# Order of the projection units at the tail of an attention body, and the Vector engine's turn for the first tail tile

A Trainium2 kernel in raw Bass, reviewed for correctness before it was run.

## The reference

~~~python
import numpy as np
import jax
import jax.numpy as jnp
def _softmax(x, axis=-1):
    return jax.nn.softmax(x, axis=axis)
def _gelu(x):
    return jax.nn.gelu(x, approximate=True)
def _silu(x):
    return jax.nn.silu(x)
def _sigmoid(x):
    return jax.nn.sigmoid(x)
def _layernorm(x, axis=-1, eps=1e-05):
    m = jnp.mean(x, axis=axis, keepdims=True)
    v = jnp.var(x, axis=axis, keepdims=True)
    return (x - m) / jnp.sqrt(v + eps)
def _scatter_add(tgt, idx, src, axis=0):
    return tgt.at[idx].add(src)
def _segment_sum(src, seg, n):
    return jax.ops.segment_sum(src, seg, n)
kernel_name = 'mk_xattn_seq_d2_seqx_r4_7c990b'
def setup_inputs(seed: int=0):
    np.random.seed(seed)
    _w = jnp.asarray
    def _rec_inputs():
        import jax
        import jax.numpy as jnp
        _rk = jax.random.key(seed)
        x = -0.000125 + 0.9999 * jax.random.normal(jax.random.fold_in(_rk, 1), (8, 256, 512), jnp.float32)
        _lenS = 256 - jax.random.randint(jax.random.fold_in(_rk, 7), (8,), 0, max(1, 256 // 4) + 1, jnp.int32)
        _lenS2 = 256 - jax.random.randint(jax.random.fold_in(_rk, 8), (8,), 0, max(1, 256 // 4) + 1, jnp.int32)
        _ctx_2048P = jax.random.normal(jax.random.fold_in(_rk, 11), (8, 16, 512), jnp.float32)
        _ctx_2048c = jax.random.dirichlet(jax.random.fold_in(_rk, 511), 0.3 * jnp.ones((16,), jnp.float32), (8, 256))
        _ctx_2048t = jnp.einsum('bsk,bkd->bsd', _ctx_2048c, _ctx_2048P)
        _ctx_2048t = _ctx_2048t * jax.lax.rsqrt(jnp.mean(jnp.square(_ctx_2048t)) + 1e-12) * 0.953939
        ctx_2048 = -1.52775e-05 + 0.999936 * (_ctx_2048t + 0.3 * jax.random.normal(jax.random.fold_in(_rk, 611), (8, 256, 512), jnp.float32))
        return (x, ctx_2048)
    x, ctx_2048 = _rec_inputs()
    def _L0_xattn_setup():
        import jax, jax.numpy as jnp
        import numpy as np
        B, C, CI, N = (16, 256, 128, 512)
        EPS = 1e-05
        def _conv1x1(w, b, x):
            return jnp.einsum('oc,bcn->bon', w, x) + b[None, :, None]
        key = jax.random.key(seed)
        ks = jax.random.split(key, 14)
        s = 0.02
        return {'x': jax.random.normal(ks[0], (B, C, N), jnp.float32), 'x_2': jax.random.normal(ks[1], (B, C, N), jnp.float32), 'theta_w': jax.random.normal(ks[2], (CI, C), jnp.float32) * s, 'theta_b': jax.random.normal(ks[3], (CI,), jnp.float32) * s, 'phi_w': jax.random.normal(ks[4], (CI, C), jnp.float32) * s, 'phi_b': jax.random.normal(ks[5], (CI,), jnp.float32) * s, 'g_w': jax.random.normal(ks[6], (CI, C), jnp.float32) * s, 'g_b': jax.random.normal(ks[7], (CI,), jnp.float32) * s, 'w_w': jax.random.normal(ks[8], (C, CI), jnp.float32) * s, 'w_b': jax.random.normal(ks[9], (C,), jnp.float32) * s, 'bn_gamma': jax.random.normal(ks[10], (C,), jnp.float32), 'bn_beta': jax.random.normal(ks[11], (C,), jnp.float32), 'bn_mean': jax.random.normal(ks[12], (C,), jnp.float32), 'bn_var': jax.random.uniform(ks[13], (C,), jnp.float32, 0.5, 1.5)}
    _L0_xattn_all = _L0_xattn_setup()
    _L0_xattn_in = {k: v for k, v in _L0_xattn_all.items() if k in ('theta_w', 'theta_b', 'phi_w', 'phi_b', 'g_w', 'g_b', 'w_w', 'w_b', 'bn_gamma', 'bn_beta', 'bn_mean', 'bn_var')}
    del _L0_xattn_all
    def _L1_xattn_setup():
        import jax, jax.numpy as jnp
        import numpy as np
        B, Q, S1, S2 = (4, 64, 512, 512)
        D, H, K, F = (512, 16, 128, 2048)
        LN_EPS = 1e-05
        def _layer_norm(x, scale, offset):
            mu = jnp.mean(x, axis=-1, keepdims=True)
            var = jnp.var(x, axis=-1, keepdims=True)
            return (x - mu) * jax.lax.rsqrt(var + LN_EPS) * scale + offset
        def _cross_attention(q_in, kv_in, wq, bq, wk, bk, wv, bv, wo, bo, bias_k, bias_v):
            b, q_len, _ = q_in.shape
            t = kv_in.shape[1]
            qh = (q_in @ wq + bq).reshape(b, q_len, H, K)
            kh = (kv_in @ wk + bk).reshape(b, t, H, K)
            vh = (kv_in @ wv + bv).reshape(b, t, H, K)
            kh = jnp.concatenate([kh, jnp.broadcast_to(bias_k, (b, 1, H, K))], axis=1)
            vh = jnp.concatenate([vh, jnp.broadcast_to(bias_v, (b, 1, H, K))], axis=1)
            scale = jnp.sqrt(jnp.asarray(K, q_in.dtype))
            logits = jnp.einsum('bqhk,bthk->bhqt', qh, kh) / scale
            weights = jax.nn.softmax(logits, axis=-1)
            ctx = jnp.einsum('bhqt,bthk->bqhk', weights, vh).reshape(b, q_len, H * K)
            return ctx @ wo + bo
        def _forward(x, xf_1, xf_2, ln1_scale, ln1_offset, wq1, bq1, wk1, bk1, wv1, bv1, wo1, bo1, bias_k1, bias_v1, ln2_scale, ln2_offset, wq2, bq2, wk2, bk2, wv2, bv2, wo2, bo2, bias_k2, bias_v2, ln_mlp_scale, ln_mlp_offset, w_fc1, b_fc1, w_fc2, b_fc2):
            res = x
            h = _layer_norm(x, ln1_scale, ln1_offset)
            x = res + _cross_attention(h, xf_1, wq1, bq1, wk1, bk1, wv1, bv1, wo1, bo1, bias_k1, bias_v1)
            res = x
            h = _layer_norm(x, ln2_scale, ln2_offset)
            x = res + _cross_attention(h, xf_2, wq2, bq2, wk2, bk2, wv2, bv2, wo2, bo2, bias_k2, bias_v2)
            h = _layer_norm(x, ln_mlp_scale, ln_mlp_offset)
            h = jax.nn.gelu(h @ w_fc1 + b_fc1, approximate=False) @ w_fc2 + b_fc2
            return x + h
        key = jax.random.key(seed)
        ks = iter(jax.random.split(key, 64))
        def rn(shape, s=0.02):
            return jax.random.normal(next(ks), shape, jnp.float32) * s
        inp = {'x': rn((B, Q, D), 1.0), 'xf_1': rn((B, S1, D), 1.0), 'xf_2': rn((B, S2, D), 1.0)}
        for i in (1, 2):
            inp[f'ln{i}_scale'] = jnp.ones((D,), jnp.float32)
            inp[f'ln{i}_offset'] = jnp.zeros((D,), jnp.float32)
            inp[f'wq{i}'] = rn((D, H * K))
            inp[f'bq{i}'] = jnp.zeros((H * K,), jnp.float32)
            inp[f'wk{i}'] = rn((D, H * K))
            inp[f'bk{i}'] = jnp.zeros((H * K,), jnp.float32)
            inp[f'wv{i}'] = rn((D, H * K))
            inp[f'bv{i}'] = jnp.zeros((H * K,), jnp.float32)
            inp[f'wo{i}'] = rn((H * K, D))
            inp[f'bo{i}'] = jnp.zeros((D,), jnp.float32)
            inp[f'bias_k{i}'] = rn((1, 1, H, K))
            inp[f'bias_v{i}'] = rn((1, 1, H, K))
        inp['ln_mlp_scale'] = jnp.ones((D,), jnp.float32)
        inp['ln_mlp_offset'] = jnp.zeros((D,), jnp.float32)
        inp['w_fc1'] = rn((D, F))
        inp['b_fc1'] = jnp.zeros((F,), jnp.float32)
        inp['w_fc2'] = rn((F, D))
        inp['b_fc2'] = jnp.zeros((D,), jnp.float32)
        return inp
    _L1_xattn_all = _L1_xattn_setup()
    _L1_xattn_in = {k: v for k, v in _L1_xattn_all.items() if k in ('ln1_scale', 'ln1_offset', 'wq1', 'bq1', 'wk1', 'bk1', 'wv1', 'bv1', 'wo1', 'bo1', 'bias_k1', 'bias_v1', 'ln2_scale', 'ln2_offset', 'wq2', 'bq2', 'wk2', 'bk2', 'wv2', 'bv2', 'wo2', 'bo2', 'bias_k2', 'bias_v2', 'ln_mlp_scale', 'ln_mlp_offset', 'w_fc1', 'b_fc1', 'w_fc2', 'b_fc2')}
    del _L1_xattn_all
    return {'x': x, 'ctx_2048': ctx_2048, 'L0_xattn_theta_w': _L0_xattn_in['theta_w'], 'L0_xattn_theta_b': _L0_xattn_in['theta_b'], 'L0_xattn_phi_w': _L0_xattn_in['phi_w'], 'L0_xattn_phi_b': _L0_xattn_in['phi_b'], 'L0_xattn_g_w': _L0_xattn_in['g_w'], 'L0_xattn_g_b': _L0_xattn_in['g_b'], 'L0_xattn_w_w': _L0_xattn_in['w_w'], 'L0_xattn_w_b': _L0_xattn_in['w_b'], 'L0_xattn_bn_gamma': _L0_xattn_in['bn_gamma'], 'L0_xattn_bn_beta': _L0_xattn_in['bn_beta'], 'L0_xattn_bn_mean': _L0_xattn_in['bn_mean'], 'L0_xattn_bn_var': _L0_xattn_in['bn_var'], 'L1_xattn_ln1_scale': _L1_xattn_in['ln1_scale'], 'L1_xattn_ln1_offset': _L1_xattn_in['ln1_offset'], 'L1_xattn_wq1': _L1_xattn_in['wq1'], 'L1_xattn_bq1': _L1_xattn_in['bq1'], 'L1_xattn_wk1': _L1_xattn_in['wk1'], 'L1_xattn_bk1': _L1_xattn_in['bk1'], 'L1_xattn_wv1': _L1_xattn_in['wv1'], 'L1_xattn_bv1': _L1_xattn_in['bv1'], 'L1_xattn_wo1': _L1_xattn_in['wo1'], 'L1_xattn_bo1': _L1_xattn_in['bo1'], 'L1_xattn_bias_k1': _L1_xattn_in['bias_k1'], 'L1_xattn_bias_v1': _L1_xattn_in['bias_v1'], 'L1_xattn_ln2_scale': _L1_xattn_in['ln2_scale'], 'L1_xattn_ln2_offset': _L1_xattn_in['ln2_offset'], 'L1_xattn_wq2': _L1_xattn_in['wq2'], 'L1_xattn_bq2': _L1_xattn_in['bq2'], 'L1_xattn_wk2': _L1_xattn_in['wk2'], 'L1_xattn_bk2': _L1_xattn_in['bk2'], 'L1_xattn_wv2': _L1_xattn_in['wv2'], 'L1_xattn_bv2': _L1_xattn_in['bv2'], 'L1_xattn_wo2': _L1_xattn_in['wo2'], 'L1_xattn_bo2': _L1_xattn_in['bo2'], 'L1_xattn_bias_k2': _L1_xattn_in['bias_k2'], 'L1_xattn_bias_v2': _L1_xattn_in['bias_v2'], 'L1_xattn_ln_mlp_scale': _L1_xattn_in['ln_mlp_scale'], 'L1_xattn_ln_mlp_offset': _L1_xattn_in['ln_mlp_offset'], 'L1_xattn_w_fc1': _L1_xattn_in['w_fc1'], 'L1_xattn_b_fc1': _L1_xattn_in['b_fc1'], 'L1_xattn_w_fc2': _L1_xattn_in['w_fc2'], 'L1_xattn_b_fc2': _L1_xattn_in['b_fc2']}
def reference(x, ctx_2048, L0_xattn_theta_w, L0_xattn_theta_b, L0_xattn_phi_w, L0_xattn_phi_b, L0_xattn_g_w, L0_xattn_g_b, L0_xattn_w_w, L0_xattn_w_b, L0_xattn_bn_gamma, L0_xattn_bn_beta, L0_xattn_bn_mean, L0_xattn_bn_var, L1_xattn_ln1_scale, L1_xattn_ln1_offset, L1_xattn_wq1, L1_xattn_bq1, L1_xattn_wk1, L1_xattn_bk1, L1_xattn_wv1, L1_xattn_bv1, L1_xattn_wo1, L1_xattn_bo1, L1_xattn_bias_k1, L1_xattn_bias_v1, L1_xattn_ln2_scale, L1_xattn_ln2_offset, L1_xattn_wq2, L1_xattn_bq2, L1_xattn_wk2, L1_xattn_bk2, L1_xattn_wv2, L1_xattn_bv2, L1_xattn_wo2, L1_xattn_bo2, L1_xattn_bias_k2, L1_xattn_bias_v2, L1_xattn_ln_mlp_scale, L1_xattn_ln_mlp_offset, L1_xattn_w_fc1, L1_xattn_b_fc1, L1_xattn_w_fc2, L1_xattn_b_fc2):
    import jax
    import jax.numpy as jnp
    def _L0_xattn_ref(x, x_2, theta_w, theta_b, phi_w, phi_b, g_w, g_b, w_w, w_b, bn_gamma, bn_beta, bn_mean, bn_var):
        import jax, jax.numpy as jnp
        import numpy as np
        B, C, CI, N = (16, 256, 128, 512)
        EPS = 1e-05
        def _conv1x1(w, b, x):
            return jnp.einsum('oc,bcn->bon', w, x) + b[None, :, None]
        g_x = _conv1x1(g_w, g_b, x_2).transpose(0, 2, 1)
        theta_x = _conv1x1(theta_w, theta_b, x).transpose(0, 2, 1)
        phi_x = _conv1x1(phi_w, phi_b, x_2)
        W = jnp.einsum('bnc,bcm->bnm', theta_x, phi_x) / phi_x.shape[-1]
        y = jnp.einsum('bnm,bmc->bnc', W, g_x).transpose(0, 2, 1)
        wy = _conv1x1(w_w, w_b, y)
        inv_std = jax.lax.rsqrt(bn_var + EPS)
        wy = bn_gamma[None, :, None] * (wy - bn_mean[None, :, None]) * inv_std[None, :, None] + bn_beta[None, :, None]
        return wy + x
    def _L1_xattn_ref(x, xf_1, xf_2, ln1_scale, ln1_offset, wq1, bq1, wk1, bk1, wv1, bv1, wo1, bo1, bias_k1, bias_v1, ln2_scale, ln2_offset, wq2, bq2, wk2, bk2, wv2, bv2, wo2, bo2, bias_k2, bias_v2, ln_mlp_scale, ln_mlp_offset, w_fc1, b_fc1, w_fc2, b_fc2):
        import jax, jax.numpy as jnp
        import numpy as np
        B, Q, S1, S2 = (4, 64, 512, 512)
        D, H, K, F = (512, 16, 128, 2048)
        LN_EPS = 1e-05
        def _layer_norm(x, scale, offset):
            mu = jnp.mean(x, axis=-1, keepdims=True)
            var = jnp.var(x, axis=-1, keepdims=True)
            return (x - mu) * jax.lax.rsqrt(var + LN_EPS) * scale + offset
        def _cross_attention(q_in, kv_in, wq, bq, wk, bk, wv, bv, wo, bo, bias_k, bias_v):
            b, q_len, _ = q_in.shape
            t = kv_in.shape[1]
            qh = (q_in @ wq + bq).reshape(b, q_len, H, K)
            kh = (kv_in @ wk + bk).reshape(b, t, H, K)
            vh = (kv_in @ wv + bv).reshape(b, t, H, K)
            kh = jnp.concatenate([kh, jnp.broadcast_to(bias_k, (b, 1, H, K))], axis=1)
            vh = jnp.concatenate([vh, jnp.broadcast_to(bias_v, (b, 1, H, K))], axis=1)
            scale = jnp.sqrt(jnp.asarray(K, q_in.dtype))
            logits = jnp.einsum('bqhk,bthk->bhqt', qh, kh) / scale
            weights = jax.nn.softmax(logits, axis=-1)
            ctx = jnp.einsum('bhqt,bthk->bqhk', weights, vh).reshape(b, q_len, H * K)
            return ctx @ wo + bo
        def _forward(x, xf_1, xf_2, ln1_scale, ln1_offset, wq1, bq1, wk1, bk1, wv1, bv1, wo1, bo1, bias_k1, bias_v1, ln2_scale, ln2_offset, wq2, bq2, wk2, bk2, wv2, bv2, wo2, bo2, bias_k2, bias_v2, ln_mlp_scale, ln_mlp_offset, w_fc1, b_fc1, w_fc2, b_fc2):
            res = x
            h = _layer_norm(x, ln1_scale, ln1_offset)
            x = res + _cross_attention(h, xf_1, wq1, bq1, wk1, bk1, wv1, bv1, wo1, bo1, bias_k1, bias_v1)
            res = x
            h = _layer_norm(x, ln2_scale, ln2_offset)
            x = res + _cross_attention(h, xf_2, wq2, bq2, wk2, bk2, wv2, bv2, wo2, bo2, bias_k2, bias_v2)
            h = _layer_norm(x, ln_mlp_scale, ln_mlp_offset)
            h = jax.nn.gelu(h @ w_fc1 + b_fc1, approximate=False) @ w_fc2 + b_fc2
            return x + h
        return _forward(x, xf_1, xf_2, ln1_scale, ln1_offset, wq1, bq1, wk1, bk1, wv1, bv1, wo1, bo1, bias_k1, bias_v1, ln2_scale, ln2_offset, wq2, bq2, wk2, bk2, wv2, bv2, wo2, bo2, bias_k2, bias_v2, ln_mlp_scale, ln_mlp_offset, w_fc1, b_fc1, w_fc2, b_fc2)
    x = _L0_xattn_ref(x, ctx_2048, L0_xattn_theta_w, L0_xattn_theta_b, L0_xattn_phi_w, L0_xattn_phi_b, L0_xattn_g_w, L0_xattn_g_b, L0_xattn_w_w, L0_xattn_w_b, L0_xattn_bn_gamma, L0_xattn_bn_beta, L0_xattn_bn_mean, L0_xattn_bn_var)
    x = _L1_xattn_ref(x, ctx_2048, ctx_2048, L1_xattn_ln1_scale, L1_xattn_ln1_offset, L1_xattn_wq1, L1_xattn_bq1, L1_xattn_wk1, L1_xattn_bk1, L1_xattn_wv1, L1_xattn_bv1, L1_xattn_wo1, L1_xattn_bo1, L1_xattn_bias_k1, L1_xattn_bias_v1, L1_xattn_ln2_scale, L1_xattn_ln2_offset, L1_xattn_wq2, L1_xattn_bq2, L1_xattn_wk2, L1_xattn_bk2, L1_xattn_wv2, L1_xattn_bv2, L1_xattn_wo2, L1_xattn_bo2, L1_xattn_bias_k2, L1_xattn_bias_v2, L1_xattn_ln_mlp_scale, L1_xattn_ln_mlp_offset, L1_xattn_w_fc1, L1_xattn_b_fc1, L1_xattn_w_fc2, L1_xattn_b_fc2)
    return x
_drawn_inputs = setup_inputs
def setup_inputs(seed=0):
    import zlib
    import numpy as np
    out = dict(_drawn_inputs(seed))
    spreads = {'L1_xattn_ln1_scale': (1.0, 0.6),
     'L1_xattn_ln1_offset': (0.0, 0.8),
     'L1_xattn_bq1': (0.0, 0.8),
     'L1_xattn_bk1': (0.0, 2.0),
     'L1_xattn_bv1': (0.0, 0.36),
     'L1_xattn_bo1': (0.0, 0.312),
     'L1_xattn_ln2_scale': (1.0, 0.6),
     'L1_xattn_ln2_offset': (0.0, 0.8),
     'L1_xattn_bq2': (0.0, 0.8),
     'L1_xattn_bk2': (0.0, 2.0),
     'L1_xattn_bv2': (0.0, 0.394),
     'L1_xattn_bo2': (0.0, 0.365),
     'L1_xattn_ln_mlp_scale': (1.0, 0.6),
     'L1_xattn_ln_mlp_offset': (0.0, 0.579),
     'L1_xattn_b_fc1': (0.0, 0.279),
     'L1_xattn_b_fc2': (0.0, 0.345)}
    factors = {'L0_xattn_theta_w': 3.481,
     'L0_xattn_theta_b': 8.0,
     'L0_xattn_phi_w': 3.337,
     'L0_xattn_phi_b': 8.0,
     'L0_xattn_g_w': 3.532,
     'L0_xattn_g_b': 8.0,
     'L0_xattn_w_w': 3.275,
     'L0_xattn_w_b': 4.371,
     'L1_xattn_wq1': 6.414,
     'L1_xattn_wk1': 6.262,
     'L1_xattn_bias_k1': 64.0,
     'L1_xattn_bias_v1': 64.0,
     'L1_xattn_wq2': 6.411,
     'L1_xattn_wk2': 6.281,
     'L1_xattn_bias_k2': 64.0,
     'L1_xattn_bias_v2': 64.0}
    for name, (base, spread) in spreads.items():
        noise = np.random.default_rng([zlib.crc32(name.encode()), seed]).standard_normal(out[name].shape)
        drawn = base * np.exp(spread * noise) if base else spread * noise
        out[name] = jnp.asarray(drawn.astype(out[name].dtype))
    for name, factor in factors.items():
        out[name] = (out[name] * factor).astype(out[name].dtype)
    return out
~~~

## The kernel before

This version passed the check below.

Parts that the change does not touch are left out, as marked.

~~~python
from contextlib import ExitStack
import numpy as np
import concourse.bass as bass
from concourse import mybir
F32 = mybir.dt.float32
F32R = mybir.dt.float32r
ALU = mybir.AluOpType
ACT = mybir.ActivationFunctionType
AX = mybir.AxisListType
B, TOK, D = 8, 256, 512
CI = 128
H, K, F = 16, 128, 2048
P = 128
EPS = 1e-5
HALVES = 2
HB = B // HALVES
TILES = HB * TOK // P
CH = D // P
LAYERS = 2
BODIES = H // 2
MBODIES = F // 256
HBODIES = LAYERS * BODIES
STREAM = HBODIES + MBODIES
SCALE = float(1.0 / np.sqrt(np.float32(K)))
ITEMS = 8
RING = 4
CR4, CR2, CR1 = 4, 2, 1
FIRST, MIDDLE, LAST, FINAL = range(4)
UNITS_A = [("q", 0, 0), ("q", 0, 1), ("k", 1, 0), ("k", 1, 1), ("v", 1, 0), ("v", 1, 1), ("q", 1, 0), ("q", 1, 1),
           ("w", 0, 0), ("w", 0, 1), ("K", 0, 0), ("w", 0, 2), ("w", 0, 3), ("K", 0, 1), ("V", 0, 0), ("w", 1, 0),
           ("w", 1, 1), ("V", 0, 1), ("w", 1, 2), ("w", 1, 3)]
def units_of(kind):
    return [u for u in UNITS_A if kind != FINAL or u[0] not in "KV"]
def per_body(what, kind=MIDDLE):
    return sum(u[0] in what for u in units_of(kind))
def before(half, e, what):
    return half * ((HBODIES - 1) * per_body(what) + per_body(what, FINAL)) + e * per_body(what)
def nth(units, c, what):
    return sum(u[0] in what for u in units[:c + 1])
ALL, OPERANDS, VS = "qkvKVw", "qkvKV", "vV"
UNITS_M = {first: [("f", 0, 0), ("f", 0, 1)] + rest for first, rest in (
    (True, [("w", 0, t) for t in range(4)] + [("f", 1, 0), ("f", 1, 1)] + [("w", 1, t) for t in range(4)]),
    (False, [("f", 1, 0), ("f", 1, 1)] + [("w", p, t) for p in range(2) for t in range(4)]))}
MUNITS = 12
def steps(kind):
    units = units_of(kind)
    halves = [(c, s) for c in range(2, len(units)) for s in ((1,) if units[c][0] == "w" else (0, 1))
              if units[c][:2] != ("w", 1)]
    out = [("U", c, s) for c in (0, 1) for s in (0, 1)]
    def fill(n):
        for _ in range(n):
            out.append(("U", *halves.pop(0)))
    def tail(t):
        out.append(("U", units.index(("w", 1, t)), 1))
    early, late = ((3, 2, 2, 3, 3, 3, 0), 0) if kind == FINAL else ((3, 3, 3, 3, 3, 3, 2), 2)
    for j, n in enumerate(early):
        out.append(("L", j))
        if j == 0:
            fill(n)
            continue
        out.append(("T", j - 1))
        fill(min(n, 1))
        if (kind, j) == (FIRST, 1):
            out.append(("Z", 1))
        fill(min(n - 1, 1) if n else 0)
        out.append(("P", j - 1))
        fill(max(n - 2, 0))
    j = ITEMS - 1
    out += [("L", j), ("T", j - 1)]
    fill(late)
    if kind == FINAL:
        out.append(("Z", 0))
    out.append(("P", j - 1))
    if kind == LAST:
        out.append(("Z", 0))
    fill(late // 2)
    out.append(("T", j))
    tail(0)
    tail(1)
    out.append(("P", j))
    fill(late // 2)
    tail(2)
    tail(3)
    assert not halves
    return out
def norm_units(kind):
    after = steps(kind)
    after = after[[a[0] for a in after].index("Z"):]
    begun = [a[1] for a in after if a[0] == "U" and (a[2] == 0 or units_of(kind)[a[1]][0] == "w")]
    assert len({c % RING for c in begun[:CH]}) == CH
    return begun[:CH]
def item(j):
    return j // 4, (j % 4) // 2, j % 2
ZUNITS = 2 * CH + 7 * HB
TO_V, TO_A = ("cT", "pg"), ("th", "M", "y", "wy")
def l0_units():
    units = [("pg", 0, 0), ("pg", 0, 1), ("th", 0, 0)]
    turns = [("cT", p, c) for p in range(2) for c in range(CH)]
    for b in range(HB):
        nxt = b + 1 < HB
        units += [("M", b, 0), turns.pop(0)]
        units += [("pg", b + 1, 0), ("pg", b + 1, 1)] if nxt else []
        units += [("y", b, 0), turns.pop(0)]
        units += [("th", b + 1, 0)] if nxt else []
        units += [("wy", b, 0), ("wy", b, 1)]
    return units
L0 = l0_units()
assert len(L0) == ZUNITS and ZUNITS % RING == 0
def l0_taken(c, by):
    return sum(u[0] in by for u in L0[:c + 1])
def bass_xattn(nc, x_in, ctx_in, thw, thb, pgw, pgb, www, bncol, wa, wk, wv, wb, hcol, vrow,
               lncol, f1col, orow, out):
    ctx = ExitStack()
    with ctx:
        def sb(name, shape, dt=F32):
            return ctx.enter_context(nc.sbuf_tensor(name, [P, *shape], dt))
        def pair(name, shape):
            return sb(name + "_hi", shape, F32R), sb(name + "_lo", shape, F32R)
        def sem(name):
            return ctx.enter_context(nc.semaphore(name))
        def f(ap):
            return ap.bitcast(F32)
        def over(names_shapes, first, size):
            at, made = first, []
            for name, shape in names_shapes:
                made.append(nc.alloc_sbuf_tensor_at(name, [P, *shape], F32, offset=at))
                at += 4 * int(np.prod(shape))
            assert at <= first + size
            return made
        def next_address():
            return -(-nc.sbuf_base // 32) * 32
        x = sb("x", [TILES, D])
        hT = pair("hT", [CH, HB * TOK])
        cT = pair("cT", [CH, HB * TOK])
        wqs = pair("wqs", [CH, 256])
        wks = pair("wks", [CH, 256])
        wvs = pair("wvs", [CH, 256])
        wos = pair("wos", [2, D])
        raw_ok = sb("raw_ok", [CH, 256])
        raw_vq = sb("raw_vq", [CH, 256])
        z = sb("z", [4, D])
        aff = sb("aff", [2, 512])
        raw_vb = sb("raw_vb", [2, 256])
        vb = sb("vb", [256])
        PT = pair("PT", [2, 256])
        probs = sb("probs", [2, 2, 258])
        tmp = sb("tmp", [2, 512])
        ident = sb("ident", [P])
        hc = sb("hc", [4, 34])
        bkx = pair("bkx", [34])
        lnc = sb("lnc", [2, 3 * CH])
        f1c = sb("f1c", [F // P])
        thb_s = sb("thb_s", [1])
        brow = sb("brow", [D])
        bnc = sb("bnc", [5, 2])
        bns = sb("bns", [2, 2])
        bnt = sb("bnt", [3, 2])
        minus_half = sb("minus_half", [4])
        stats = sb("stats", [4, 6])
        mv = sb("mv", [4, 2])
        vpe = sb("vpe", [4])
        rstd = sb("rstd", [4])
        mx = sb("mx", [2, 2])
        nm = sb("nm", [2, 2])
        sums = sb("sums", [2, 2])
        rs = sb("rs", [2, 2])
        at = next_address()
        qT = pair("qT", [2, 512])
        wth, wpg, www_s, pgb_s = over([("wth", [2, CI]), ("wpg", [2, 2 * CI]), ("www_s", [TOK]),
                                       ("pgb_s", [2 * CI])], at, nc.sbuf_base - at)
        at = next_address()
        kT = pair("kT", [2, 2, 2, 258])
        v = pair("v", [2, 4, 256])
        x0, c0 = over([("x0", [TILES, D]), ("c0", [TILES, D])], at, nc.sbuf_base - at)
        at = next_address()
        oT = pair("oT", [2, 2, 512])
        pg, th, y, msb = over([("pg", [4, 256]), ("th", [D]), ("y", [D]), ("msb", [P])], at, nc.sbuf_base - at)
        U = ctx.enter_context(nc.psum_tensor("U", [P, RING, 512], F32))
        S = ctx.enter_context(nc.psum_tensor("S", [P, 2, 512], F32))
        T = ctx.enter_context(nc.psum_tensor("T", [P, 2, 256], F32))
        O = ctx.enter_context(nc.psum_tensor("O", [P, 512], F32))
# ... lines 182 to 194 left out
        brow_in, apart = sem("brow_in"), sem("apart")
        a_unit, a_free, a_hi, a_v32 = (sem("a_" + s) for s in ("unit", "free", "hi", "v32"))
        a_logit, a_T, a_pv = (sem("a_" + s) for s in ("logit", "T", "pv"))
        a_rawmax, a_max, a_exp, a_rcp, a_prob = (sem("a_" + s) for s in ("rawmax", "max", "exp", "rcp", "prob"))
# ... lines 199 to 217 left out
        def _(sp):
# ... lines 219 to 234 left out
            def weights(half, layer, g):
                e = layer * BODIES + g
                n = kept(sp, half * HBODIES + e)
                E = kept(sp, half * STREAM + e)
# ... lines 239 to 270 left out
        def _(pool):
# ... lines 272 to 275 left out
            pool.wait_ge(ident_zero, 2)
            pool.affine_select(out=ident[:], in_=ident[:], compare_op=ALU.not_equal, fill=1.0, base=0,
                               pattern=[[-1, P]], channel_multiplier=1).then_inc(ident_ready, 1)
            pool.wait_ge(bn_step, 1)
# ... lines 280 to 292 left out
            HI_HALF = 4 * HBODIES + 2 * MBODIES
# ... lines 294 to 301 left out
            def attention(half, layer, g, kind):
                e = layer * BODIES + g
                n = pool.snap(half * HBODIES + e)
                E = pool.snap(half * STREAM + e)
# ... lines 306 to 308 left out
                if kind == FIRST:
                    rsqrt(l, 1)
                ub = pool.snap(before(half, e, ALL))
                pool.wait_ge(a_unit, ub + CR1)
                pool.wait_ge(m_unit, half * (MUNITS * MBODIES) + CR1)
                halve(wos, raw_ok[:].rearrange("p (c a) n -> p c (a n)", c=2), "o", E * 16 + 16, hi0 + 1).then_inc(split["o"], 1)
                if kind == FIRST:
                    add_bias(l, 1)
                pool.wait_ge(a_unit, ub + units.index(("k", 1, 1)) + 1 + CR1)
                halve(wks, raw_ok, "k", n * 16 + 32, hi0 + 2).then_inc(split["k"], 1)
                pool.wait_ge(a_free, ub + units.index(("v", 1, 1)) + 1 + CR4)
                halve_v(n + 2, hi0 + 3).then_inc(split["v"], 1)
                pool.wait_ge(a_unit, ub + units.index(("q", 1, 1)) + 1 + CR1)
                halve(wqs, raw_vq, "q", E * 16 + 32, hi0 + 4).then_inc(split["q"], 1)
                if kind >= LAST:
                    rsqrt(l + 1, 0)
                    add_bias(l + 1, 0)
            def mlp(half, g, first):
                m = pool.snap(half * MBODIES + g)
                E = pool.snap(half * STREAM + g + HBODIES)
# ... lines 329 to 334 left out
                if first:
                    add_bias(half * 3 + 2, 1)
                pool.wait_ge(m_unit, m * MUNITS + UNITS_M[first].index(("f", 1, 1)) + 1 + CR1)
                halve(wqs, raw_vq, "q", E * 16 + 32, hi0 + 2).then_inc(split["q"], 1)
            with pool.Fori(0, HALVES) as half:
                rsqrt(half * 3, 0)
                add_bias(half * 3, 0)
                for layer in range(LAYERS):
                    attention(half, layer, 0, FIRST)
                    with pool.Fori(1, BODIES - 1) as g:
                        attention(half, layer, g, MIDDLE)
                    attention(half, layer, BODIES - 1, FINAL if layer == LAYERS - 1 else LAST)
                mlp(half, 0, True)
                with pool.Fori(1, MBODIES) as g:
                    mlp(half, g, False)
        @block.tensor
        def _(pe):
# ... lines 352 to 377 left out
            def l0(half):
                pe.wait_ge(m_free, half * (8 * MBODIES) + CR4)
                pe.wait_ge(l0_w, half * 64 + 64)
                seen = set()
                for c, (kind, b, part) in enumerate(L0):
# ... lines 383 to 405 left out
                    elif kind == "M":
                        pe.wait_ge(z_free_v, half * nv + l0_taken(L0.index(("pg", b, 1)), TO_V))
                        for ch in range(CH):
                            mm = pe.matmul(o[:, 0:P], pg[:, ch, 0:P], pg[:, ch, P:2 * P], start=ch == 0, stop=ch == CH - 1)
                    elif kind == "y":
                        pe.wait_ge(z_free_a, half * na + l0_taken(L0.index(("M", b, 0)), TO_A))
                        mm = pe.matmul(o, msb[:], th[:], start=True, stop=True)
                    else:
                        if part == 0:
                            pe.wait_ge(z_free_a, half * na + l0_taken(L0.index(("y", b, 0)), TO_A))
                        mm = pe.matmul(o, www_s[:, part * P:part * P + P], y[:], start=True, stop=True)
                    mm.then_inc(z_unit, 1)
# ... lines 418 to 432 left out
            def attention(half, layer, g, kind):
                e = layer * BODIES + g
                n = half * HBODIES + e
                units = units_of(kind)
                ub = pe.snap(before(half, e, ALL))
                jb = pe.snap(n * ITEMS)
                E = pe.snap(half * STREAM + e)
                l = half * 3 + layer
                if kind == FIRST:
                    pe.wait_ge(pro_free, half * 4 + 4)
                def unit(c, s, turned):
                    what, p, i = units[c]
                    if s == 0 or what == "w":
                        pe.wait_ge(a_free, ub + c - RING + 1 + CR4)
                        if turned is not None:
                            pe.wait_ge(ln_affine, turned)
                    if c == 0 and s == 0:
                        pe.wait_ge(split["q"], E + 1)
                        if kind == FIRST:
# ... lines 452 to 472 left out
                def logits(j):
                    p, h, b = item(j)
                    if b == 0:
                        pe.wait_ge(a_free, ub + units.index(("q", p, h)) + 1 + CR4)
                    pe.wait_ge(a_exp, jb + j + CR1)
                    for qt in range(2):
# ... lines 479 to 498 left out
                for what, *a in steps(kind):
# ... lines 500 to 507 left out
                    else:
                        p, ln, nxt = a[0], l if kind == FIRST else l + 1, norm_units(kind)
                        norm(ln, p, nxt, a_free, [ub + c - RING + 1 + CR4 for c in nxt])
                        turned = {c: ln * 8 + 4 * p + ch + 1 for ch, c in enumerate(nxt)}
            def mlp(half, g, first):
                m = half * MBODIES + g
                E = pe.snap(half * STREAM + g + HBODIES)
# ... lines 515 to 517 left out
                for c, (what, p, i) in enumerate(units):
                    if first and (what, p, i) == ("w", 0, 0):
                        norm_mlp(half, l, m)
                    if first and c in range(2, 6):
                        pe.wait_ge(ln_affine, l * 8 + 4 + c - 2 + 1)
                    b_what = (units[c - RING] if c >= RING else ("w", 1, c))[0]
                    if b_what == "w":
                        done = sum(u[0] == "w" for u in units[:c - RING + 1]) if c >= RING else c - 3
                        if not (first and c < 2):
                            pe.wait_ge(m_free, m * 8 + done + CR4)
                        else:
                            pe.wait_ge(a_free, before(half + 1, 0, ALL) - 3 + c + CR4)
                    else:
                        pe.wait_ge(m_gelu, m * 4 + sum(u[0] == "f" for u in units[:c - RING + 1]))
# ... lines 532 to 543 left out
            def norm_mlp(half, l, m):
                pe.wait_ge(ln_z, l * TILES + 8)
                for ch in range(CH):
                    if ch < 2:
                        pe.wait_ge(a_free, before(half + 1, 0, ALL) - 1 + ch + CR4)
                    else:
                        pe.wait_ge(m_gelu, m * 4 + ch - 1)
# ... lines 551 to 554 left out
            with pe.Fori(0, HALVES) as half:
# ... lines 556 to 559 left out
                for layer in range(LAYERS):
                    attention(half, layer, 0, FIRST)
                    with pe.Fori(1, BODIES - 1) as g:
                        attention(half, layer, g, MIDDLE)
                    attention(half, layer, BODIES - 1, FINAL if layer == LAYERS - 1 else LAST)
                mlp(half, 0, True)
                with pe.Fori(1, MBODIES) as g:
                    mlp(half, g, False)
        @block.scalar
        def _(act):
# ... lines 570 to 573 left out
            ZU_A, ZU_V = l0_taken(ZUNITS, TO_A), l0_taken(ZUNITS, TO_V)
            def l0(half):
                for c, (kind, b, part) in enumerate(L0):
                    o = bank(c)
                    if kind == "pg":
                        continue
                    act.wait_ge(z_unit, half * ZUNITS + c + 1)
                    if kind == "cT":
# ... lines 582 to 609 left out
            def attention(half, layer, g, kind):
                e = layer * BODIES + g
                n = half * HBODIES + e
                units = units_of(kind)
                ub = act.snap(before(half, e, ALL))
                jb = act.snap(n * ITEMS)
                vb4 = act.snap(before(half, e, VS))
                head = kept(act, e * 2)
                def unit_hi(c):
                    what, p, i = units[c]
                    if what == "q":
                        wait_apart(act, a_unit, ub + c + 1 + CR1)
                        act.activation(qslot(0, i), bank(c), ACT.Identity,
                                       bias=hc[:, 0, bass.ds(head + i, 1)]).then_inc(a_hi, 1)
                    elif what in "kK":
                        wait_apart(act, a_unit, ub + c + 1 + CR1)
                        act.activation(kview(0, p, i), two(bank(c)), ACT.Identity,
                                       bias=hc[:, 1, bass.ds(head + i + 2 * (what == "K"), 1)]).then_inc(a_hi, 1)
# ... lines 628 to 647 left out
                for what, *a in steps(kind):
# ... lines 649 to 654 left out
                    elif what == "T":
                        turned_hi(*a)
                        if a[0] + 1 < ITEMS:
                            softmax(a[0] + 1)
                    elif what == "P":
# ... lines 660 to 664 left out
            def mlp(half, g, first):
                m = half * MBODIES + g
                done = 0
                for c, (what, p, i) in enumerate(UNITS_M[first]):
                    if first and c == 2:
                        norm(half * 3 + 2, 2, 1, range(2, 6))
                    if what == "f":
# ... lines 672 to 676 left out
            with act.Fori(0, HALVES) as half:
# ... lines 678 to 682 left out
                for layer in range(LAYERS):
                    attention(half, layer, 0, FIRST)
                    with act.Fori(1, BODIES - 1) as g:
                        attention(half, layer, g, MIDDLE)
                    attention(half, layer, BODIES - 1, FINAL if layer == LAYERS - 1 else LAST)
                mlp(half, 0, True)
                with act.Fori(1, MBODIES) as g:
                    mlp(half, g, False)
                act.wait_ge(m_free, half * (8 * MBODIES) + 8 * MBODIES + CR4)
                for p in range(2):
                    act.dma_start(out[bass.ds(half * 2 + p, 1)].rearrange("a t p n -> p (a t) n"),
# ... lines 694 to 696 left out
        def _(dve):
            for s, k in ((m_free, CR4), (a_free, CR4), (z_x, CR2), (ln_h, CR2), (a_pt, CR1), (a_o, CR1), (m_act, CR2)):
                dve.sem_inc(s, k)
            dve.wait_ge(consts_in, 16 * 5)
# ... lines 701 to 710 left out
            dve.wait_ge(bk_lo, 1)
            def tile_stats(t):
                dve.bn_stats(stats[:, t % 4, :], x[:, t, :]).then_inc(ln_stats, 1)
            def moments(l, p):
                for t in range(4):
                    wait_apart(dve, ln_stats, l * 8 + 4 * p + t + 1)
                    dve.bn_aggr(mv[:, t, :], stats[:, t, :]).then_inc(ln_mv, 1)
                dve.wait_ge(ln_mv, l * 8 + 4 * p + 4)
                dve.tensor_scalar(vpe[:], mv[:, :, 1], EPS, None, ALU.add).then_inc(ln_eps, 1)
            def normalise(l, p):
                dve.wait_ge(ln_rstd, l * 2 + p + 1)
                for t in range(4):
                    dve.tensor_scalar(z[:, t, :], x[:, 4 * p + t, :], mv[:, t, 0:1], rstd[:, t:t + 1],
                                      ALU.subtract, ALU.mult).then_inc(ln_z, 1)
            def l0(half):
                his = 0
                for c, (kind, b, part) in enumerate(L0):
                    o = bank(c)
                    if kind == "cT":
                        his += 1
                        dve.wait_ge(z_hi, half * 8 + his)
                        to = slice(b * 512, b * 512 + 512)
                        dve.tensor_tensor(cT[1][:, part, to], o, f(cT[0][:, part, to]), ALU.subtract).then_inc(z_free_v, 1)
                    elif kind == "pg":
                        dve.wait_ge(z_unit, half * ZUNITS + c + 1)
                        dve.tensor_tensor(pg[:, 2 * part:2 * part + 2, :], two(o),
                                          pgb_s[:].unsqueeze(1).to_broadcast([P, 2, 256]), ALU.add).then_inc(z_free_v, 1)
                    elif kind == "wy":
                        k = 2 * b + part
                        if k == 0:
                            dve.wait_ge(stored, half * 32 + CR1)
                        dve.wait_ge(z_free_a, half * l0_taken(ZUNITS, TO_A) + l0_taken(c, TO_A))
                        dve.tensor_tensor(x[:, k, :], tmp[:, part, :], x0[:, k, :], ALU.add).then_inc(z_x, 1)
                        dve.wait_ge(z_x, half * TILES + k + 1 + CR2)
                        tile_stats(k)
                        if k == 3:
                            moments(half * 3, 0)
                        if k == 4:
                            normalise(half * 3, 0)
            def k_lo(c, p, h, hi, hi_count, col, bk_col):
                for part in range(2):
                    dve.tensor_copy(kT[part][:, p, h, :, 256:258],
                                    bk_col(f(bkx[part][:])).unsqueeze(2).to_broadcast([P, 2, 2]))
                dve.wait_ge(hi, hi_count)
                return dve.scalar_tensor_tensor(out=kview(1, p, h), in0=two(bank(c)), scalar=col,
                                                in1=f(kview(0, p, h)), op0=ALU.add, op1=ALU.subtract)
            def v_lo(c, p, i, v32, v_count, hi, hi_count):
                dve.tensor_tensor(two(tmp[:, i, :]), two(bank(c)), vb[:].unsqueeze(1).to_broadcast([P, 2, 256]),
                                  ALU.add).then_inc(v32, 1)
                dve.wait_ge(v32, v_count)
                dve.wait_ge(hi, hi_count)
                return dve.tensor_tensor(vview(1, p, i), two(tmp[:, i, :]), f(vview(0, p, i)), ALU.subtract)
            def prologue(half):
                dve.wait_ge(z_x, half * TILES + TILES + CR2)
                for c in range(4):
                    dve.wait_ge(pro_unit, half * 4 + c + 1)
                    if c < 2:
                        ins = k_lo(c, 0, c, pro_hi, half * 4 + c + 1, hc[:, 1, c:c + 1], lambda t, c=c: t[:, c:c + 1])
                    else:
                        ins = v_lo(c, 0, c - 2, pro_v32, half * 2 + c - 1, pro_hi, half * 4 + c + 1)
                    ins.then_inc(pro_free, 1)
            def spread(l, p):
                for ch in range(CH):
                    k = p * CH + ch
                    to = slice(p * 512, p * 512 + 512)
                    dve.wait_ge(ln_affine, l * 8 + k + 1)
                    dve.tensor_copy(hT[0][:, ch, to], aff[:, k % 2, :]).then_inc(ln_hi, 1)
                    dve.wait_ge(ln_hi, l * 8 + k + 1)
                    dve.tensor_tensor(hT[1][:, ch, to], aff[:, k % 2, :], f(hT[0][:, ch, to]), ALU.subtract).then_inc(ln_h, 1)
            def attention(half, layer, g, kind):
                e = layer * BODIES + g
                n = half * HBODIES + e
                units = units_of(kind)
                ub = dve.snap(before(half, e, ALL))
                jb = dve.snap(n * ITEMS)
                hb = dve.snap(before(half, e, OPERANDS))
                vb4 = dve.snap(before(half, e, VS))
                head = kept(dve, e * 2)
                l = half * 3 + layer
                def unit_lo(c):
                    what, p, i = units[c]
                    hi_count = hb + nth(units, c, OPERANDS)
                    if what == "q":
                        dve.wait_ge(a_hi, hi_count)
                        ins = dve.scalar_tensor_tensor(out=qslot(1, i), in0=bank(c), scalar=hc[:, 0, bass.ds(head + i, 1)],
                                                       in1=f(qslot(0, i)), op0=ALU.add, op1=ALU.subtract)
                    elif what in "kK":
                        at = head + i + 2 * (what == "K")
                        dve.wait_ge(a_unit, ub + c + 1 + CR1)
                        ins = k_lo(c, p, i, a_hi, hi_count, hc[:, 1, bass.ds(at, 1)], lambda t: t[:, bass.ds(at, 1)])
                    elif what in "vV":
                        if i == 0:
                            dve.wait_ge(split["v"], n + 1 + (what == "V"))
                        dve.wait_ge(a_unit, ub + c + 1 + CR1)
                        ins = v_lo(c, p, i, a_v32, vb4 + nth(units, c, VS), a_hi, hi_count)
                    else:
                        if kind == FIRST and i == 0:
                            dve.wait_ge(ln_bias, l * 8 + 4 * p + 4 + CR1)
                        t = 4 * p + i
                        dve.wait_ge(a_unit, ub + c + 1 + CR1)
                        ins = dve.tensor_tensor(x[:, t, :], x[:, t, :], bank(c), ALU.add)
                    ins.then_inc(a_free, 1)
                def max_of(j):
                    dve.wait_ge(a_logit, jb + j + 1)
                    dve.tensor_reduce(mx[:, j % 2, :], S[:, :, 0:257], AX.X, ALU.max).then_inc(a_rawmax, 1)
                    dve.wait_ge(a_rawmax, jb + j + 1)
                    dve.tensor_scalar(nm[:, j % 2, :], mx[:, j % 2, :], -SCALE, None, ALU.mult).then_inc(a_max, 1)
                def divide(j):
                    r = j % 2
                    dve.wait_ge(a_exp, jb + j + 1 + CR1)
                    dve.reciprocal(rs[:, r, :], sums[:, r, :]).then_inc(a_rcp, 1)
                    dve.wait_ge(a_rcp, jb + j + 1)
                    for qt in range(2):
                        ins = dve.tensor_scalar(probs[:, r, qt, 0:256], probs[:, r, qt, 0:256], rs[:, r, qt:qt + 1], None, ALU.mult)
                    ins.then_inc(a_prob, 1)
                def turned_lo(j):
                    dve.wait_ge(a_pthi, jb + j + 1)
                    dve.tensor_tensor(PT[1][:], T[:], f(PT[0][:]), ALU.subtract).then_inc(a_pt, 1)
                def o_lo(j):
                    p, h, b = item(j)
                    to = slice(b * 256, b * 256 + 256)
                    dve.wait_ge(a_ohi, jb + j + 1)
                    dve.scalar_tensor_tensor(out=oT[1][:, p, h, to], in0=O[:, 0:256], scalar=hc[:, 3, bass.ds(head + h, 1)],
                                             in1=f(oT[0][:, p, h, to]), op0=ALU.add, op1=ALU.subtract).then_inc(a_o, 1)
                if kind == FIRST:
                    dve.wait_ge(z_x, half * TILES + TILES + CR2)
                    dve.wait_ge(a_free, ub + CR4)
                    moments(l, 1)
                for what, *a in steps(kind):
                    if what == "U":
                        c, s = a
                        if s == 1:
                            unit_lo(c)
                        if kind == FIRST and a == [1, 1]:
                            normalise(l, 1)
                        if kind >= LAST and units[c][0] == "w":
                            dve.wait_ge(a_free, ub + c + 1 + CR4)
                            tile_stats(4 * units[c][1] + units[c][2])
                        if kind >= LAST and units[c] == ("w", 0, 3):
                            moments(l + 1, 0)
                    elif what == "L":
                        max_of(*a)
                        if kind >= LAST and a[0] == ITEMS - 2:
                            normalise(l + 1, 0)
                        if a[0] == 0:
                            divide(0)
                    elif what == "T":
                        turned_lo(*a)
                        if a[0] + 1 < ITEMS:
                            divide(a[0] + 1)
                    elif what == "P":
                        o_lo(*a)
                    else:
                        spread(l if kind == FIRST else l + 1, a[0])
            def mlp(half, g, first):
                m = half * MBODIES + g
                l = half * 3 + 2
                fs = ws = 0
                if first:
                    dve.wait_ge(a_free, before(half + 1, 0, ALL) + CR4)
                    moments(l, 1)
                    normalise(l, 1)
                for c, (what, p, i) in enumerate(UNITS_M[first]):
                    if first and c == 2:
                        spread(l, 1)
                    if what == "f":
                        fs += 1
                        dve.wait_ge(m_gelu, m * 4 + fs)
                        dve.tensor_copy(oT[0][:, p, i, :], tmp[:, i, :]).then_inc(m_hi, 1)
                        dve.wait_ge(m_hi, m * 4 + fs)
                        dve.tensor_tensor(oT[1][:, p, i, :], tmp[:, i, :], f(oT[0][:, p, i, :]), ALU.subtract).then_inc(m_act, 1)
                    else:
                        if first and i == 0:
                            dve.wait_ge(ln_bias, l * 8 + 4 * p + 4 + CR1)
                        t = 4 * p + i
                        dve.wait_ge(m_unit, m * MUNITS + c + 1 + CR1)
                        dve.tensor_tensor(x[:, t, :], x[:, t, :], bank(c), ALU.add).then_inc(m_free, 1)
            with dve.Fori(0, HALVES) as half:
                l0(half)
                spread(half * 3, 0)
                prologue(half)
                for layer in range(LAYERS):
                    attention(half, layer, 0, FIRST)
                    with dve.Fori(1, BODIES - 1) as g:
                        attention(half, layer, g, MIDDLE)
                    attention(half, layer, BODIES - 1, FINAL if layer == LAYERS - 1 else LAST)
                mlp(half, 0, True)
                with dve.Fori(1, MBODIES) as g:
                    mlp(half, g, False)
def _laid_out(i):
    a = {k.replace("L0_xattn_", "").replace("L1_xattn_", "L1"): np.ascontiguousarray(v) for k, v in i.items()}
    def col(vec):
        return vec.reshape(-1, P).T
    def heads(*vecs):
        c = col(np.concatenate([v.reshape(-1) for v in vecs]))
        return np.concatenate([c, c[:, :2]], 1)
    def in_groups(w):
        return w.reshape(CH, P, -1, 256).transpose(2, 1, 0, 3)
    def out_groups(w):
        return w.reshape(-1, 2, P, D).transpose(0, 2, 1, 3)
    def both(name):
        return [a[f"L1{name}1"], a[f"L1{name}2"]]
    q = np.concatenate([in_groups(w) for w in both("wq")] + [in_groups(a["L1w_fc1"])])
    k, v = (np.concatenate([in_groups(w) for w in both(s)]) for s in ("wk", "wv"))
    vr = np.stack([np.concatenate([r.reshape(-1) for r in both(s)]).reshape(HBODIES, 256) for s in ("bv", "bias_v")], 1)
    tiles = (HALVES * 2, 4, P, D)
    lns = [[a[f"L1ln{n}_{s}"] for n in ("1", "2", "_mlp")] for s in ("scale", "offset")]
    return {
        "x_in": a["x"].reshape(tiles),
        "ctx_in": a["ctx_2048"].reshape(tiles),
        "thw": a["theta_w"].T.reshape(2, P, CI).transpose(1, 0, 2),
        "thb": col(a["theta_b"]),
        "pgw": np.concatenate([a["phi_w"].T, a["g_w"].T], 1).reshape(2, P, 2 * CI).transpose(1, 0, 2),
        "pgb": np.concatenate([a["phi_b"], a["g_b"]]),
        "www": a["w_w"].T,
        "bncol": np.stack([col(a[s]) for s in ("bn_gamma", "bn_beta", "bn_mean", "bn_var", "w_b")], 1),
        "wa": np.concatenate([q, q[:1]]),
        "wk": np.concatenate([k, k[:1]]),
        "wv": np.concatenate([v, v[:1]]),
        "wb": np.concatenate([out_groups(w) for w in both("wo")] + [out_groups(a["L1w_fc2"])]),
        "hcol": np.stack([heads(*both(s)) for s in ("bq", "bk", "bias_k", "bias_v")], 1),
        "vrow": np.concatenate([vr, vr[:1]]),
        "lncol": np.stack([np.concatenate([col(x) for x in r], 1) for r in lns], 1),
        "f1col": col(a["L1b_fc1"]),
        "orow": np.stack([*both("bo"), a["L1b_fc2"]]),
    }
def kernel(**inputs):
    import concourse.bacc as bacc
    from concourse.bass_utils import run_bass_kernel_spmd
    nc = bacc.Bacc("TRN2", target_bir_lowering=False, num_devices=1)
    arrays = {k: np.ascontiguousarray(v) for k, v in _laid_out(inputs).items()}
    args = [nc.dram_tensor(k, v.shape, mybir.dt.from_np(v.dtype), kind="ExternalInput").ap() for k, v in arrays.items()]
    out = nc.dram_tensor("out", (HALVES * 2, 4, P, D), F32, kind="ExternalOutput").ap()
    bass_xattn(nc, *args, out)
    r = run_bass_kernel_spmd(nc, [arrays], core_ids=[0])
    return r.results[0]["out"].reshape(B, TOK, D)
~~~

## The change

The change moves the second next-body value unit `("V", 0, 1)` ahead of the four pair-1 output-projection units, so that those four end the unit list together. The step schedule now issues the last half of that value unit right after the last probability transpose. It also places the second tail projection before or after the last PV product, depending on the body kind. On the Vector engine the residual add for `("w", 1, 0)` is put off until after `o_lo` of the last item, so the low half of the last attention output is ready sooner for the remaining projections.

~~~diff
--- before.py
+++ after.py
@@ -26,10 +26,10 @@
 RING = 4
 CR4, CR2, CR1 = 4, 2, 1
 FIRST, MIDDLE, LAST, FINAL = range(4)
 UNITS_A = [("q", 0, 0), ("q", 0, 1), ("k", 1, 0), ("k", 1, 1), ("v", 1, 0), ("v", 1, 1), ("q", 1, 0), ("q", 1, 1),
-           ("w", 0, 0), ("w", 0, 1), ("K", 0, 0), ("w", 0, 2), ("w", 0, 3), ("K", 0, 1), ("V", 0, 0), ("w", 1, 0),
-           ("w", 1, 1), ("V", 0, 1), ("w", 1, 2), ("w", 1, 3)]
+           ("w", 0, 0), ("w", 0, 1), ("K", 0, 0), ("w", 0, 2), ("w", 0, 3), ("K", 0, 1), ("V", 0, 0), ("V", 0, 1),
+           ("w", 1, 0), ("w", 1, 1), ("w", 1, 2), ("w", 1, 3)]
 def units_of(kind):
     return [u for u in UNITS_A if kind != FINAL or u[0] not in "KV"]
 def per_body(what, kind=MIDDLE):
     return sum(u[0] in what for u in units_of(kind))
@@ -74,12 +74,15 @@
     if kind == LAST:
         out.append(("Z", 0))
     fill(late // 2)
     out.append(("T", j))
+    fill(late // 2)
     tail(0)
-    tail(1)
+    if kind == FINAL:
+        tail(1)
     out.append(("P", j))
-    fill(late // 2)
+    if kind != FINAL:
+        tail(1)
     tail(2)
     tail(3)
     assert not halves
     return out
@@ -809,8 +812,12 @@
                         t = 4 * p + i
                         dve.wait_ge(a_unit, ub + c + 1 + CR1)
                         ins = dve.tensor_tensor(x[:, t, :], x[:, t, :], bank(c), ALU.add)
                     ins.then_inc(a_free, 1)
+                def stats_of(c):
+                    if kind >= LAST and units[c][0] == "w":
+                        dve.wait_ge(a_free, ub + c + 1 + CR4)
+                        tile_stats(4 * units[c][1] + units[c][2])
                 def max_of(j):
                     dve.wait_ge(a_logit, jb + j + 1)
                     dve.tensor_reduce(mx[:, j % 2, :], S[:, :, 0:257], AX.X, ALU.max).then_inc(a_rawmax, 1)
                     dve.wait_ge(a_rawmax, jb + j + 1)
@@ -838,15 +845,14 @@
                     moments(l, 1)
                 for what, *a in steps(kind):
                     if what == "U":
                         c, s = a
-                        if s == 1:
-                            unit_lo(c)
+                        if s == 0 or units[c] == ("w", 1, 0):
+                            continue
+                        unit_lo(c)
                         if kind == FIRST and a == [1, 1]:
                             normalise(l, 1)
-                        if kind >= LAST and units[c][0] == "w":
-                            dve.wait_ge(a_free, ub + c + 1 + CR4)
-                            tile_stats(4 * units[c][1] + units[c][2])
+                        stats_of(c)
                         if kind >= LAST and units[c] == ("w", 0, 3):
                             moments(l + 1, 0)
                     elif what == "L":
                         max_of(*a)
@@ -859,8 +865,11 @@
                         if a[0] + 1 < ITEMS:
                             divide(a[0] + 1)
                     elif what == "P":
                         o_lo(*a)
+                        if a[0] == ITEMS - 1:
+                            unit_lo(units.index(("w", 1, 0)))
+                            stats_of(units.index(("w", 1, 0)))
                     else:
                         spread(l if kind == FIRST else l + 1, a[0])
             def mlp(half, g, first):
                 m = half * MBODIES + g
~~~

## The check

The check is the build for the chip, then a run in the instruction-level simulator with its race detector on. The run must end, and the outputs must be finite and agree with the reference within bounds. The ways it can end:

A. it passes
B. a data race: two accesses to the same memory (SBUF, PSUM or DRAM) that nothing orders, a PSUM bank conflict among them
C. a semaphore race: a wait that different increments can meet, or an increment or clear that is not ordered with a wait and can change what the wait sees
D. deadlock or hang: instructions wait on each other for ever, whether the build finds the cycle, the simulator stops, or the run times out
E. NaN or inf turns up in an output or on the way
F. wrong values: finite, but they differ from the reference by more than the check allows
G. a read of memory that was never written or still holds another tile's data, or an access out of bounds
H. the build refuses the kernel: no space, an operand or instruction that the hardware rules do not allow, or a check of the builder such as low-precision accumulation
I. the chip stops the program with an error

## The review, before the run

**Schedule counts.** In FIRST, MIDDLE and LAST bodies, `halves` has 24 entries: 12 for units 2–7, 4 for `w 0,*`, and 8 for K and V. The fills are 20 early, then 2+1+1. FINAL has 16 entries against 3+2+2+3+3+3+0. `assert not halves` holds for every kind.

**Unit indices.** In a 20-unit body `V 0,1` is now unit 15 and `w 1,0..3` are units 16–19. PE finishes 14, 15, 16, 17, 18, 19 in that order, so `a_unit` still counts by index. The order among `qkvKV` is unchanged, so the `nth` counts for `a_hi` and `a_v32` hold.

**Ring banks.** Unit 15 needs unit 11 freed, and 16–19 need 12–15. The next body's unit 0 needs unit 16. DVE frees all of these in time in the 20-unit kinds.

**LAST norm banks.** `norm_units` gives 15, 16, 17, 18, which are four distinct banks. The largest wait is unit 14 freed. `V 0,0` is finished before the `Z` step, so `spread` can complete.

**Operands.** Tail tiles 0 and 1 read pair-1 columns 0:256, which are items 4 and 6. Item 7 writes columns 256:512, so `o_lo(7)` does not touch what `tail(0)` or `tail(1)` reads. Writing `v` for pair 0 earlier is safe, since its readers end at P3.

**DVE order in FIRST, MIDDLE and LAST.** The sequence is `turned_lo(7)`, unit 15, skip unit 16, `o_lo(7)`, unit 16, then 17, 18, 19. `tail(1)` comes after `("P", 7)`, so `a_free` still rises in index order. This is safe.

**DVE order in FINAL.** This place deserves the least trust. FINAL has no K or V units, so `w 1,0..3` are units 12–15. `steps` emits `("T", 7)`, `tail(0)`, then `if kind == FINAL: tail(1)`, and only then `("P", 7)`.

DVE walks the same list. `tail(0)` hits `units[c] == ("w", 1, 0)` and is skipped by `continue`. `tail(1)` then runs `unit_lo(13)` before unit 12 has been handled. Unit 12 is handled only inside the `"P"` branch, after `o_lo(7)`.

The semaphore values in half 0, where `e` = 15, are as follows:
- `ub` = 15·20 = 300.
- `a_free` starts with the credit of 4. Units 0–11 of this body bring it to 300+12+4 = 316.
- `unit_lo(13)` adds one, giving 317.
- `stats_of(13)` runs because `kind >= LAST`. It executes `dve.wait_ge(a_free, ub + c + 1 + CR4)`, which is 300+13+1+4 = 318.

The missing increment is unit 12's. It comes from `unit_lo(units.index(("w", 1, 0)))`, which stands later in DVE's own stream. In the code shown `a_free` is raised only by `unit_lo` and the starting credit. The PE and mlp waits, such as `before(half + 1, 0, ALL) + CR4`, also need exactly one increment per unit.

The Trainium skill's PSUM page describes the VectorE queue as strict FIFO, so nothing behind the wait can pass it. DVE waits on itself for ever. PE, ACT and Pool then stop on DVE's semaphores.

The old code called `unit_lo(12)` and then `unit_lo(13)`, so each wait was met by the increment just issued. FIRST and MIDDLE skip the statistics wait, and LAST has the right order. The hang therefore first shows in the last attention body of layer 1, first half.

**What might fail earlier.** The bodies before that point show no new unordered pair. Residual reads of `U` are ordered by `a_unit`, bank reuse by `a_free`, and each statistics read of `x` by its `a_free` wait. Some sync and PE lines are left out; a hard-coded unit offset there is a small risk. Shapes, dtypes and allocations are unchanged.

Chances: A 2%, B 2%, C 2%, D 91%, E 0.5%, F 1%, G 0.5%, H 0.5%, I 0.5%.

Forecast: D.

## The result

The version deadlocked.

~~~text
DeadlockException: Deadlock detected!
simulate(): machine quiescent with 21 timeline(s) still parked — deadlock:
  core 0 I-4504: parked on DeviceAcquire { device: Engine { engine: PE, component: WAIT_STAGE }, role: OTHER, parts: DeviceParts { mask: 65535, mode: 0 } }
  core 0 I-4504: parked on SemWait { wait: SyncWait { sync_type: semaphore, id: 163, ant_name: Some("a_o"), wait_mode: sem_ge_reg, wait_value: None, wait_reg: Some("PE_tmp_4489") }, receive_overhead_ns: 29 }
  core 0 I-4505: parked on DeviceAcquire { device: Engine { engine: PE, component: WAIT_STAGE }, role: OTHER, parts: DeviceParts { mask: 65535, mode: 0 } }
  core 0 I-4506: parked on DeviceAcquire { device: Engine { engine: PE, component: WAIT_STAGE }, role: OTHER, parts: DeviceParts { mask: 65535, mode: 0 } }
  core 0 I-4507: parked on DeviceAcquire { device: Engine { engine: PE, component: WAIT_STAGE }, role: OTHER, parts: DeviceParts { mask: 65535, mode: 0 } }
  core 0 I-4508: parked on DeviceAcquire { device: Engine { engine: PE, component: WAIT_STAGE }, role: OTHER, parts: DeviceParts { mask: 65535, mode: 0 } }
  core 0 I-4509: parked on DeviceAcquire { device: Engine { engine: PE, component: WAIT_STAGE }, role: OTHER, parts: DeviceParts { mask: 65535, mode: 0 } }
  core 0 I-4511: parked on DeviceAcquire { device: Engine { engine: PE, component: WAIT_STAGE }, role: OTHER, parts: DeviceParts { mask: 65535, mode: 0 } }
  core 0 I-6274: parked on SemWait { wait: SyncWait { sync_type: semaphore, id: 164, ant_name: Some("m_unit"), wait_mode: sem_ge_reg, wait_value: None, wait_reg: Some("Activation_tmp_6271") }, receive_overhead_ns: 4 }
  core 0 I-8585: parked on SemWait { wait: SyncWait { sync_type: semaphore, id: 149, ant_name: Some("a_free"), wait_mode: sem_ge_reg, wait_value: None, wait_reg: Some("DVE_tmp_8582") }, receive_overhead_ns: 7 }
  core 0 I-8587: parked on DeviceAcquire { device: Engine { engine: DVE, component: WAIT_STAGE }, role: OTHER, parts: DeviceParts { mask: 65535, mode: 0 } }
  core 0 I-8589: parked on DeviceAcquire { device: Engine { engine: DVE, component: WAIT_STAGE }, role: OTHER, parts: DeviceParts { mask: 65535, mode: 0 } }
  core 0 I-8591: parked on DeviceAcquire { device: Engine { engine: DVE, component: WAIT_STAGE }, role: OTHER, parts: DeviceParts { mask: 65535, mode: 0 } }
  core 0 I-8818: parked on SemWait { wait: SyncWait { sync_type: semaphore, id: 125, ant_name: Some("split_o"), wait_mode: sem_ge_reg, wait_value: None, wait_reg: Some("SP_tmp_189") }, receive_overhead_ns: 0 }
[cut]
~~~

## The repair

A later version passed the same check. Against the failing version:

~~~diff
--- before.py
+++ after.py
@@ -71,23 +71,20 @@
     if kind == FINAL:
         out.append(("Z", 0))
     out.append(("P", j - 1))
     if kind == LAST:
         out.append(("Z", 0))
     fill(late // 2)
     out.append(("T", j))
     fill(late // 2)
     tail(0)
-    if kind == FINAL:
-        tail(1)
     out.append(("P", j))
-    if kind != FINAL:
-        tail(1)
+    tail(1)
     tail(2)
     tail(3)
     assert not halves
     return out
 def norm_units(kind):
     after = steps(kind)
     after = after[[a[0] for a in after].index("Z"):]
     begun = [a[1] for a in after if a[0] == "U" and (a[2] == 0 or units_of(kind)[a[1]][0] == "w")]
     assert len({c % RING for c in begun[:CH]}) == CH
~~~

## Why

In a FINAL body the Vector engine waits for a count that can only be reached by work later in its own stream.

Three pieces of the change combine:

- `steps` emits, for FINAL, `tail(0)`, then `tail(1)` under `if kind == FINAL:`, and only afterwards `out.append(("P", j))` for item 7.
- The Vector engine skips the first tail tile: `if s == 0 or units[c] == ("w", 1, 0): continue`.
- It handles that tile only in the `"P"` branch, after `o_lo(*a)`, under `if a[0] == ITEMS - 1:`.

FINAL has no K or V units, so `("w", 1, 0)` is unit 12 and `("w", 1, 1)` is unit 13. FINAL is first reached in half 0 at `e` = 15, where `ub` = 15·20 = 300. The starting credit on `a_free` is 4.

The Vector engine's order there is as follows:

1. Units 0 to 11 are done, so `a_free` is 300+12+4 = 316.
2. `tail(0)` is skipped.
3. `tail(1)` runs `unit_lo(13)`, so `a_free` is 317.
4. `stats_of(13)` runs, because `kind >= LAST`. Its `dve.wait_ge(a_free, ub + c + 1 + CR4)` asks for 318.
5. `o_lo(7)`, which raises `a_o`, comes next in code order.
6. `unit_lo(12)`, which holds the missing increment, comes after that.

The wait at step 4 precedes its own increment at step 6 on the same in-order engine, so it never ends.

The message agrees. I-8585 is parked on `a_free` with a DVE register, and later DVE instructions queue behind it at the wait stage. PE's I-4504 is parked on `a_o`, and in the Vector engine's code the next `a_o` increment stands after the stuck wait. An Activation instruction is parked on `m_unit`, which belongs to the mlp phase after the last attention body.

That pairing also excludes the other Vector waits on `a_free`. The FIRST wait and the earlier statistics waits would be before the mlp phase. The later statistics waits and the mlp wait would come after every `o_lo`, so PE would not be short of `a_o`.

FIRST and MIDDLE bodies take no statistics wait. LAST already had `("P", 7)` before `tail(1)`.

The repair deletes FINAL's early `tail(1)` and puts `tail(1)` after `("P", j)` for every kind. FINAL then runs `o_lo(7)` and `unit_lo(12)`, giving 317, and `stats_of(12)` asks for 317. Next comes `unit_lo(13)`, giving 318, and `stats_of(13)` asks for 318.

This is a cure: increments come in index order again, and no wait is weakened. The deleted `if kind != FINAL:` changes nothing for the other kinds, whose order was already this one. The Vector-side code from the change is untouched and passes with the repaired schedule.

Removing the wait alone would not be a cure (not run). `a_free` is a plain count, and unit 13's increment would then stand for unit 12.

The wait values are not printed and the log is cut. The trip is therefore counted from the code, not read from the message. The PE line behind I-4504 and Pool's state are not shown. Sync's wait on `split_o` is taken as a consequence.

## On a chip

It would very likely hang on a chip too: the wait and its only missing increment sit in one engine's program, and the Trainium skill's PSUM page calls the VectorE queue strict FIFO, so nothing behind the wait can pass it. The Trainium skill's page on debugging hangs lists unsatisfiable semaphore waits among the usual causes. This rests on the code and those pages; no chip run is shown.

## The review in hindsight

The forecast was right and so was the cause. The deciding step was to walk the Vector engine through the FINAL list separately from the other kinds: "`tail(1)` then runs `unit_lo(13)` before unit 12 has been handled." The review then put numbers on it, 317 held against 318 asked, and checked that the missing increment stands later in the same stream.

It also explained why FIRST, MIDDLE and LAST survive, which ties the fault to one body kind.

One phrase is loose: "PE, ACT and Pool then stop on DVE's semaphores." The log shows the Activation engine on `m_unit`, a count of matmul units that the Vector engine itself waits on, so that engine is held up through PE. Pool's state does not appear in the part of the log printed.

## What to carry to other kernels

When one engine puts off a unit that every engine takes from a shared schedule, check for each body kind that no later unit comes between the skip and the deferred call. If the semaphore counts units by index, an out-of-order increment leaves the later unit's wait one short and can let a wait for the deferred unit pass too early. When the short wait stands ahead of the missing increment on the same in-order engine, that engine hangs on itself. Work the count out with numbers for the special last body, since the common bodies may take no such wait.
